# Reworked timing model that places the row-maximum uses among the attention steps

A Trainium2 kernel in raw Bass, reviewed for correctness before it was run.

## The reference

~~~python
import numpy as np
import jax
import jax.numpy as jnp
def _softmax(x, axis=-1):
    return jax.nn.softmax(x, axis=axis)
def _gelu(x):
    return jax.nn.gelu(x, approximate=True)
def _silu(x):
    return jax.nn.silu(x)
def _sigmoid(x):
    return jax.nn.sigmoid(x)
def _layernorm(x, axis=-1, eps=1e-05):
    m = jnp.mean(x, axis=axis, keepdims=True)
    v = jnp.var(x, axis=axis, keepdims=True)
    return (x - m) / jnp.sqrt(v + eps)
def _scatter_add(tgt, idx, src, axis=0):
    return tgt.at[idx].add(src)
def _segment_sum(src, seg, n):
    return jax.ops.segment_sum(src, seg, n)
kernel_name = 'mk_prb_d1_jaxref_r4_9d404d'
def setup_inputs(seed: int=0):
    np.random.seed(seed)
    _w = jnp.asarray
    def _L0_attn_setup():
        import jax, jax.numpy as jnp
        import numpy as np
        B, S, HID = (1, 512, 1024)
        NH, NKV = (32, 8)
        HD = HID // NH
        GROUPS = NH // NKV
        ROPE_THETA = 10000.0
        def _rope_cos_sin(seq_len, head_dim, dtype=jnp.float32):
            inv_freq = 1.0 / ROPE_THETA ** (jnp.arange(0, head_dim, 2, dtype=jnp.float32) / head_dim)
            t = jnp.arange(seq_len, dtype=jnp.float32)
            freqs = jnp.outer(t, inv_freq)
            emb = jnp.concatenate([freqs, freqs], axis=-1)
            return (jnp.cos(emb).astype(dtype), jnp.sin(emb).astype(dtype))
        def _rotate_half(x):
            x1, x2 = jnp.split(x, 2, axis=-1)
            return jnp.concatenate([-x2, x1], axis=-1)
        def _apply_rope(x, cos, sin):
            return x * cos[None, None] + _rotate_half(x) * sin[None, None]
        key = jax.random.key(seed)
        k1, k2, k3, k4, k5 = jax.random.split(key, 5)
        return {'hidden_states': jax.random.normal(k1, (B, S, HID), jnp.float32), 'Wq': jax.random.normal(k2, (NH * HD, HID), jnp.float32) * 0.02, 'Wk': jax.random.normal(k3, (NKV * HD, HID), jnp.float32) * 0.02, 'Wv': jax.random.normal(k4, (NKV * HD, HID), jnp.float32) * 0.02, 'Wo': jax.random.normal(k5, (HID, NH * HD), jnp.float32) * 0.02}
    _L0_attn_in = _L0_attn_setup()
    def _L0_ffn_setup():
        import jax, jax.numpy as jnp
        import numpy as np
        B, S, D, O, E, R = (2, 1024, 1024, 1024, 8, 16)
        TOP_K = 2
        SCALING = 32.0 / 16.0
        key = jax.random.key(seed)
        k = jax.random.split(key, 6)
        x = jax.random.normal(k[0], (B, S, D), dtype=jnp.float32)
        W_base = jax.random.normal(k[1], (O, D), dtype=jnp.float32) * 0.02
        b_base = jax.random.normal(k[2], (O,), dtype=jnp.float32) * 0.02
        W_router = jax.random.normal(k[3], (E, D), dtype=jnp.float32) * 0.01
        lora_A = jax.random.normal(k[4], (E, R, D), dtype=jnp.float32) * (1.0 / np.sqrt(D))
        lora_B = jax.random.normal(k[5], (E, O, R), dtype=jnp.float32) * 0.02
        return {'x': x, 'W_base': W_base, 'b_base': b_base, 'W_router': W_router, 'lora_A': lora_A, 'lora_B': lora_B}
    _L0_ffn_in = _L0_ffn_setup()
    _d = {'L0_attn_hidden_states': _L0_attn_in['hidden_states'], 'L0_attn_Wq': _L0_attn_in['Wq'], 'L0_attn_Wk': _L0_attn_in['Wk'], 'L0_attn_Wv': _L0_attn_in['Wv'], 'L0_attn_Wo': _L0_attn_in['Wo'], 'L0_ffn_W_base': _L0_ffn_in['W_base'], 'L0_ffn_b_base': _L0_ffn_in['b_base'], 'L0_ffn_W_router': _L0_ffn_in['W_router'], 'L0_ffn_lora_A': _L0_ffn_in['lora_A'], 'L0_ffn_lora_B': _L0_ffn_in['lora_B']}
    _x0 = _d['L0_attn_hidden_states']
    _d['L0_attn_hidden_states'] = jax.random.normal(jax.random.fold_in(jax.random.key(seed), 1), (2, 2048, 1024), dtype=_x0.dtype)
    del _x0
    return _d
def reference(L0_attn_hidden_states, L0_attn_Wq, L0_attn_Wk, L0_attn_Wv, L0_attn_Wo, L0_ffn_W_base, L0_ffn_b_base, L0_ffn_W_router, L0_ffn_lora_A, L0_ffn_lora_B):
    def _L0_attn_ref(hidden_states, Wq, Wk, Wv, Wo):
        import jax, jax.numpy as jnp
        import numpy as np
        B, S, HID = (1, 512, 1024)
        NH, NKV = (32, 8)
        HD = HID // NH
        GROUPS = NH // NKV
        ROPE_THETA = 10000.0
        def _rope_cos_sin(seq_len, head_dim, dtype=jnp.float32):
            inv_freq = 1.0 / ROPE_THETA ** (jnp.arange(0, head_dim, 2, dtype=jnp.float32) / head_dim)
            t = jnp.arange(seq_len, dtype=jnp.float32)
            freqs = jnp.outer(t, inv_freq)
            emb = jnp.concatenate([freqs, freqs], axis=-1)
            return (jnp.cos(emb).astype(dtype), jnp.sin(emb).astype(dtype))
        def _rotate_half(x):
            x1, x2 = jnp.split(x, 2, axis=-1)
            return jnp.concatenate([-x2, x1], axis=-1)
        def _apply_rope(x, cos, sin):
            return x * cos[None, None] + _rotate_half(x) * sin[None, None]
        bsz, q_len, _ = hidden_states.shape
        q = (hidden_states @ Wq.T).reshape(bsz, q_len, NH, HD).transpose(0, 2, 1, 3)
        k = (hidden_states @ Wk.T).reshape(bsz, q_len, NKV, HD).transpose(0, 2, 1, 3)
        v = (hidden_states @ Wv.T).reshape(bsz, q_len, NKV, HD).transpose(0, 2, 1, 3)
        cos, sin = _rope_cos_sin(q_len, HD, hidden_states.dtype)
        q = _apply_rope(q, cos, sin)
        k = _apply_rope(k, cos, sin)
        k = jnp.repeat(k, GROUPS, axis=1)
        v = jnp.repeat(v, GROUPS, axis=1)
        scale = 1.0 / jnp.sqrt(jnp.asarray(HD, hidden_states.dtype))
        logits = jnp.einsum('bhqd,bhkd->bhqk', q, k) * scale
        causal = jnp.tril(jnp.ones((q_len, q_len), dtype=bool))
        logits = jnp.where(causal[None, None], logits, jnp.finfo(logits.dtype).min)
        attn = jax.nn.softmax(logits, axis=-1)
        out = jnp.einsum('bhqk,bhkd->bhqd', attn, v)
        out = out.transpose(0, 2, 1, 3).reshape(bsz, q_len, NH * HD)
        return out @ Wo.T
    def _L0_ffn_ref(x, W_base, b_base, W_router, lora_A, lora_B):
        import jax, jax.numpy as jnp
        import numpy as np
        B, S, D, O, E, R = (2, 1024, 1024, 1024, 8, 16)
        TOP_K = 2
        SCALING = 32.0 / 16.0
        d = x.shape[-1]
        n_experts = W_router.shape[0]
        xf = x.reshape(-1, d)
        logits = xf @ W_router.T
        probs = jax.nn.softmax(logits, axis=-1)
        topk_p, topk_i = jax.lax.top_k(probs, TOP_K)
        topk_p = topk_p / jnp.sum(topk_p, axis=-1, keepdims=True)
        w = jnp.sum(jax.nn.one_hot(topk_i, n_experts, dtype=xf.dtype) * topk_p[..., None], axis=1)
        h = jnp.einsum('td,erd->ter', xf, lora_A)
        lora_out = jnp.einsum('ter,eor,te->to', h, lora_B, w) * SCALING
        base = x @ W_base.T + b_base
        return base + lora_out.reshape(x.shape[:-1] + (W_base.shape[0],))
    x = L0_attn_hidden_states
    xn = _layernorm(x, axis=-1)
    x = x + _L0_attn_ref(xn, L0_attn_Wq, L0_attn_Wk, L0_attn_Wv, L0_attn_Wo) + _L0_ffn_ref(xn, L0_ffn_W_base, L0_ffn_b_base, L0_ffn_W_router, L0_ffn_lora_A, L0_ffn_lora_B)
    return x
_drawn_inputs = setup_inputs
def setup_inputs(seed=0):
    import zlib
    import numpy as np
    out = dict(_drawn_inputs(seed))
    spreads = {}
    factors = {'L0_attn_Wq': 5.396, 'L0_attn_Wk': 4.622, 'L0_ffn_b_base': 3.438}
    for name, (base, spread) in spreads.items():
        noise = np.random.default_rng([zlib.crc32(name.encode()), seed]).standard_normal(out[name].shape)
        drawn = base * np.exp(spread * noise) if base else spread * noise
        out[name] = jnp.asarray(drawn.astype(out[name].dtype))
    for name, factor in factors.items():
        out[name] = (out[name] * factor).astype(out[name].dtype)
    return out
~~~

## The kernel before

This version passed the check below.

Parts that the change does not touch are left out, as marked.

~~~python
from contextlib import ExitStack
import concourse.bass as bass
from concourse import mybir
F32 = mybir.dt.float32
F32R = mybir.dt.float32r
BF16 = mybir.dt.bfloat16
U32 = mybir.dt.uint32
ALU = mybir.AluOpType
ACT = mybir.ActivationFunctionType
AX = mybir.AxisListType
P = 128
BATCH, SEQ, HID = 2, 2048, 1024
NH, NKV, HD = 32, 8, 32
GQ = NH // NKV
HALF = HD // 2
EXPERTS, RANK = 8, 16
TOKENS = BATCH * SEQ
TILES = TOKENS // P
KT = HID // P
KVW = NKV * HD
QKVW = HID + 2 * KVW
BANK = 512
QKH = NH + NKV
FT = QKH * HD // P
GROUPS = BATCH * NKV
CH = SEQ // BANK
KTILES = SEQ // P
PER = BANK // P
EPS = 1e-5
SM_SCALE = float(HD) ** -0.5
LORA_SCALE = 2.0
MROW = 3 * HD
KROWS = MROW + 2
ADW = EXPERTS * RANK
ARW = ADW + EXPERTS
class Scope:
    def __init__(self, nc, ctx, tag):
        self.nc, self.ctx, self.tag = nc, ctx, tag
    def sb(self, name, shape, dtype):
        return self.ctx.enter_context(self.nc.sbuf_tensor(f"{self.tag}_{name}", shape, dtype))
    def ps(self, name, shape, dtype=F32):
        return self.ctx.enter_context(self.nc.psum_tensor(f"{self.tag}_{name}", shape, dtype))
    def sem(self, name):
        return self.ctx.enter_context(self.nc.semaphore(f"{self.tag}_{name}"))
# ... lines 45 to 52 left out
def before(n, k):
    return isinstance(n, int) and n < k
def wait_alone(eng, sem, value, waited):
    eng.wait_ge(sem, value)
    eng.sem_inc(waited, 1)
def three_passes(pe, out, sta_hi, sta_lo, mov_hi, mov_lo, first, last):
    pe.matmul(out, sta_hi, mov_hi, start=first, stop=False)
    pe.matmul(out, sta_hi, mov_lo, start=False, stop=False)
    return pe.matmul(out, sta_lo, mov_hi, start=False, stop=last)
def project_qkv(nc, x, wq, wk, wv, rope, ident_d, q_s, k_s, v_s):
    with ExitStack() as ctx:
        s = Scope(nc, ctx, "p1")
        NAT = 4
# ... lines 66 to 116 left out
        NW = len(weights)
        BANKS = QKVW // BANK
# ... lines 119 to 122 left out
        def _(sp):
# ... lines 124 to 136 left out
            def store(n, u):
                toks = bass.ds(n * P, P)
                wait_alone(sp, v_ok, n + 1, waited)
                sp.dma_start(v_s[toks, :], v_t[:, u, :]).then_inc(v_out[u], 16)
                for half, f, ready in ((0, f_hi, fh_ok), (1, f_lo, fl_ok)):
                    wait_alone(sp, ready, n + 1, waited)
                    sp.dma_start(q_s[half, :, toks].rearrange("(f p) t -> p f t", p=P),
                                 f[:, 0:HID // P, :].bitcast(F32)).then_inc(f_out, 16)
                    sp.dma_start(k_s[half, :, toks].rearrange("(f p) t -> p f t", p=P),
                                 f[:, HID // P:FT, :].bitcast(F32)).then_inc(f_out, 16)
            load(2, 0)
            by_pairs(sp, TILES - 4, lambda n, u: (load(n + 3, 1 - u), store(n, u)))
            load(TILES - 1, 1)
            for n in range(TILES - 4, TILES):
# ... lines 151 to 155 left out
        def _(pool):
# ... lines 157 to 170 left out
            def tile(n, u):
                if not (isinstance(n, int) and n == TILES - 1):
                    rstd_of(n + 1, 1 - u)
                rotate(n, u)
            by_pairs(pool, TILES, tile)
        @block.scalar
        def _(act):
# ... lines 178 to 197 left out
            def tile(n, u):
                if not (isinstance(n, int) and n == TILES - 1):
                    x_hi(n + 1, 1 - u)
                if not before(n, 1):
# ... lines 202 to 204 left out
            f_hi_copy(TILES - 1)
        @block.tensor
        def _(pe):
            pe.wait_ge(consts_in, 16)
            for n in range(NW):
                pe.wait_ge(w_in[n % NAT], 16 * (n // NAT + 1))
                if n >= 2:
                    pe.wait_ge(w_hi_ok, n - 1)
                    pe.wait_ge(w_lo_ok, n - 1)
                for k in range(KT):
                    mm = pe.transpose(w_ps[n % 2][:, k * P:(k + 1) * P], w_nat[:, n % NAT, k * P:(k + 1) * P], ident[:])
                mm.then_inc(w_tp, 1)
            def turn_x(n, u):
                pe.wait_ge(xn_ok, n + 1)
                if before(n, 1):
                    pe.wait_ge(w_hi_ok, NW)
                    pe.wait_ge(w_lo_ok, NW)
                else:
                    pe.wait_ge(xh_ok, n)
                    pe.wait_ge(xl_ok, n)
                for k in range(KT):
                    mm = pe.transpose(tp[:, k * P:(k + 1) * P], x_t[:, u, k * P:(k + 1) * P], ident[:])
                mm.then_inc(tp_ok, 1)
            def products(n, u, c):
                if c == 0:
                    pe.wait_ge(xh_ok, n + 1)
                    pe.wait_ge(xl_ok, n + 1)
                if not before(n, 1):
                    pe.wait_ge(cs_ok, BANKS * (n - 1) + c + 1)
                    if c == BANKS - 1:
                        pe.wait_ge(v_ok, n)
                cols = slice(c * BANK, (c + 1) * BANK)
                for k in range(KT):
                    mm = three_passes(pe, qkv[:, cols], xt_hi[:, u, k, :], xt_lo[:, u, k, :],
                                      w_hi[:, k, cols], w_lo[:, k, cols], k == 0, k == KT - 1)
                mm.then_inc(mm_ok, 1)
            def turn_f(n):
                pe.wait_ge(rot_ok, n + 1)
                if not before(n, 1):
                    pe.wait_ge(fh_ok, n)
                    pe.wait_ge(fl_ok, n)
                for f in range(FT):
                    mm = pe.transpose(ft[:, f * P:(f + 1) * P], rot[:, f * P:(f + 1) * P], ident[:])
                mm.then_inc(ft_ok, 1)
            turn_x(0, 0)
            def tile(n, u):
                products(n, u, 0)
                if not (isinstance(n, int) and n == TILES - 1):
                    turn_x(n + 1, 1 - u)
                products(n, u, 1)
                if not before(n, 1):
                    turn_f(n - 1)
                products(n, u, 2)
            by_pairs(pe, TILES, tile)
            turn_f(TILES - 1)
        @block.vector
        def _(dve):
            for n, (_, _, col) in enumerate(weights):
                dve.wait_ge(w_hi_ok, n + 1)
                dve.tensor_tensor(w_lo[:, :, col:col + P], w_ps[n % 2].rearrange("p (k c) -> p k c", k=KT),
                                  w_hi[:, :, col:col + P].bitcast(F32), ALU.subtract).then_inc(w_lo_ok, 1)
            def normalise(n, u):
                dve.wait_ge(x_in[u], 8 * (n - u) + 16)
                for c in range(HID // BANK):
                    dve.bn_stats(bn[:, u, c, :], x_t[:, u, c * BANK:(c + 1) * BANK]).then_inc(bn_ok, 1)
                wait_alone(dve, bn_ok, 2 * n + 2, waited)
                dve.bn_aggr(mean_var[:, u, :], bn[:, u].rearrange("p c s -> p (c s)")).then_inc(agg_ok, 1)
                dve.wait_ge(agg_ok, n + 1)
                dve.wait_ge(rstd_ok, n + 1)
                dve.tensor_scalar(x_t[:, u, :], x_t[:, u, :], mean_var[:, u, 0:1], rstd[:, u:u + 1],
                                  ALU.subtract, ALU.mult).then_inc(xn_ok, 1)
            def x_lo(n, u):
                dve.wait_ge(xh_ok, n + 1)
                dve.tensor_tensor(xt_lo[:, u].rearrange("p k c -> p (k c)"), tp[:],
                                  xt_hi[:, u].rearrange("p k c -> p (k c)").bitcast(F32),
                                  ALU.subtract).then_inc(xl_ok, 1)
            def rotary(n, u, c):
                h0, h1 = heads_in[c]
                dve.wait_ge(mm_ok, BANKS * n + c + 1)
                if c == 0 and not before(n, 1):
                    dve.wait_ge(rot_ok, n)
                q = qkv[:, h0 * HD:h1 * HD].rearrange("p (h d) -> p h d", d=HD)
                table = rope_t[:, bass.ds(n, 1), :]
                wide = lambda a, b: table[:, :, a:b].broadcast_to([P, h1 - h0, b - a])
                dve.tensor_tensor(by_cos[:, h0:h1, :], q, wide(0, HD), ALU.mult)
                dve.tensor_tensor(by_sin[:, h0:h1, 0:HALF], q[:, :, HALF:HD], wide(HD, HD + HALF), ALU.mult)
                dve.tensor_tensor(by_sin[:, h0:h1, HALF:HD], q[:, :, 0:HALF], wide(HD + HALF, 2 * HD),
                                  ALU.mult).then_inc(cs_ok, 1)
            def f_lo_sub(n):
                dve.wait_ge(fh_ok, n + 1)
                dve.tensor_tensor(f_lo[:].rearrange("p f c -> p (f c)"), ft[:, 0:FT * P],
                                  f_hi[:].rearrange("p f c -> p (f c)").bitcast(F32), ALU.subtract).then_inc(fl_ok, 1)
            normalise(0, 0)
            x_lo(0, 0)
            dve.wait_ge(rope_in, 16)
            def tile(n, u):
                if not (isinstance(n, int) and n == TILES - 1):
                    normalise(n + 1, 1 - u)
                rotary(n, u, 0)
                if not (isinstance(n, int) and n == TILES - 1):
                    x_lo(n + 1, 1 - u)
                rotary(n, u, 1)
                if not before(n, 1):
                    f_lo_sub(n - 1)
                rotary(n, u, 2)
            by_pairs(dve, TILES, tile)
            f_lo_sub(TILES - 1)
STEPS = [(c, j) for c in range(CH) for j in range(PER * (c + 1))]
NS = len(STEPS)
LAST = [STEPS.index((c, PER * (c + 1) - 1)) for c in range(CH)]
SLOTS = 6
RING = 3
HEADS = GQ * NS
CHAIN = 6
AHEAD = 11
NP = 8
COL, VEC_COL, VEC_FIXED, VEC_STEP, TURN, NORM, EARLY, LATE = 1 / 2.2, 1.04, 100, 100, 700, 600, 700, 3000
def max_order():
    uses, due = [], []
    for i in range(KTILES):
        for h in range(GQ):
            for c in range(i // PER + 1):
                uses.append(("piece", i, h, c))
                if due and due[0][0] == len(uses):
                    uses.append(("turn", due.pop(0)[1]))
        due.append((len(uses) + CHAIN, i))
    assert len(due) == 1
    return uses + [("turn", KTILES - 1)]
ORDER = max_order()
N_USES = len(ORDER)
N_PIECES = sum(use[0] == "piece" for use in ORDER)
HEAD = ORDER.index(("turn", AHEAD - 1)) + 1
def freed(n):
    if n < RING:
        return ORDER[max(range(n, N_USES, RING))][0], 0
    kind = ORDER[n - RING][0]
    return kind, sum(use[0] == kind for use in ORDER[:n - RING + 1])
def head_freed(k):
    return k - RING + 1 if k >= RING else max(range(k, HEADS, RING)) + 1 - HEADS
def piece_width(use):
    _, i, _, c = use
    return (i % PER + 1) * P if c == i // PER else BANK
def max_schedule():
    uses = [(0, n, ORDER[n]) for n in range(HEAD, N_USES)] + [(1, n, ORDER[n]) for n in range(HEAD)]
    def vector_work(use):
        return piece_width(use) * VEC_COL + VEC_FIXED if use[0] == "piece" else 0
    def tensor_work(t, slot):
        c, j = STEPS[t]
        width = lambda x: BANK - max(0, STEPS[x][1] - PER * STEPS[x][0]) * P
        if slot in (2, 4):
            return GQ * COL * (width(t) if slot == 4 else sum(width(x) for x in SUMMED.get(t, [])))
        return width((t + 1) % NS) * COL
    slots = [(t, slot) for t in range(NS) for slot in range(SLOTS)]
    todo, total = sum(vector_work(use) for _, _, use in uses), sum(tensor_work(*x) for x in slots)
    free = {HEAD - k: 0 for k in range(1, RING + 1)}
    schedule, now, vector, done, passed, staged = {}, 0, 0, 0, 0, {}
    k = HEAD
    for x in slots:
        if x[0] - 3 in LAST and x[1] < 4:
            vector = max(vector, now) + NORM
        while uses:
            nxt, n, use = uses[0]
            work = vector_work(use)
            late = todo * passed / total - done - work
            ready = free[k - RING]
            if use[0] == "turn":
                ready = max(ready, staged.get(use[1], 0))
            if x != slots[-1] and (late < -EARLY or (ready > now and late < LATE)):
                break
            now = max(now, ready)
            if use[0] == "piece":
                now += piece_width(use) * COL
                vector = max(vector, now) + work
                free[k] = vector
                if use[2] == GQ - 1 and use[3] == use[1] // PER:
                    staged[use[1]] = vector + 3 * VEC_STEP
                    vector += VEC_STEP
            else:
                now += BANK * COL
                free[k] = now + TURN
            done += work
            k += 1
            schedule.setdefault(x, []).append(uses.pop(0))
        passed += tensor_work(*x)
        now += tensor_work(*x)
    assert not uses, len(uses)
    for (t, _), here in schedule.items():
        for nxt, _, use in here:
            if use[0] == "turn" and nxt == 0:
                assert t + 1 < STEPS.index((use[1] // PER, 0)), "turned in time for its chunk"
    return schedule
def sum_schedule():
    added, summed = {}, {}
    for c in range(CH):
        for j in range(0, PER * (c + 1), PER):
            t = STEPS.index((c, j))
            if c == CH - 1 and j == PER * c:
                for k in range(PER):
                    summed.setdefault(t + k + 1, []).append(t + k)
                continue
            whole = j < PER * c
            for k in range(1, PER):
                added[t + k] = t
            summed.setdefault(t + 5 + whole, []).append(t)
    return added, summed
ADDED, SUMMED = sum_schedule()
USES = max_schedule()
SUM_ORDER = [(n, x) for n in sorted(SUMMED) for x in SUMMED[n]]
ADDS = sorted(ADDED)
N_V = NS + 1
LOADS = 7
def attention(nc, q_s, k_s, v_s, ident_d, mask_d, o_s):
    with ExitStack() as ctx:
        s = Scope(nc, ctx, "p2")
        ident = s.sb("ident", [P, P], F32)
        identr = s.sb("identr", [P, P], F32R)
        identb = s.sb("identb", [P, P], BF16)
        masks_f = s.sb("masks_f", [P, 2, P], F32)
        masks = s.sb("masks", [P, 2, P], BF16)
        ones = s.sb("ones", [P, HD], F32)
        q_st = [s.sb(f"q_st{u}", [P, GQ, SEQ], F32R) for u in range(2)]
        k_st = [s.sb(f"k_st{u}", [P, SEQ], F32R) for u in range(2)]
        v_st = [s.sb(f"v_st{u}", [P, KTILES, HD], F32) for u in range(2)]
        probs = s.sb("probs", [P, NP, GQ, BANK], F32)
        mx = s.sb("mx", [P, 2, GQ, CH], F32)
        neg_max = s.sb("neg_max", [P, 2, GQ], F32)
        stage = s.sb("stage", [P, 2, GQ, KROWS], F32R)
        o_raw = s.sb("o_raw", [P, BANK], F32)
        sum_t = s.sb("sum_t", [P, BANK], F32)
        recip_t = s.sb("recip_t", [P, BANK // HD], F32)
        recip = s.sb("recip", [P, BANK], F32)
        o_n = s.sb("o_n", [P, 2, BANK], F32)
        o_hi = s.sb("o_hi", [P, 2, BANK], F32R)
        o_lo = s.sb("o_lo", [P, 2, BANK], F32R)
        st = s.ps("st", [P, RING, BANK])
        sm = s.ps("sm", [P, RING, BANK])
        o_ps = s.ps("o", [P, BANK])
        sum_ps = s.ps("sum", [P, BANK])
        consts_in = s.sem("consts_in")
        waited = s.sem("waited")
        set_ok = s.sem("set_ok")
        cast_ok = s.sem("cast_ok")
        loaded = [[s.sem(f"loaded{u}{c}") for c in range(CH)] for u in range(2)]
        sm_ok = s.sem("sm_ok")
        piece_used = s.sem("piece_used")
        turn_used = s.sem("turn_used")
        m_ok = s.sem("m_ok")
        stage_ok = s.sem("stage_ok")
        st_ok = s.sem("st_ok")
        p_ok = s.sem("p_ok")
        v_ok = s.sem("v_ok")
        add_ok = s.sem("add_ok")
        o_left = s.sem("o_left")
        sum_left = s.sem("sum_left")
        recip_ok = s.sem("recip_ok")
        norm_ok = s.sem("norm_ok")
        oh_ok = s.sem("oh_ok")
        ol_ok = s.sem("ol_ok")
        o_out = [s.sem("o_out0"), s.sem("o_out1")]
        def by_groups(eng, body):
            with eng.Fori(0, GROUPS // 2 - 1) as i:
                body(2 * i, 0, True)
                body(2 * i + 1, 1, True)
            body(GROUPS - 2, 0, True)
            body(GROUPS - 1, 1, False)
        def probs_of(g, t):
            return HEADS * g + GQ * (t + 1) + RING
        def steps_done(g, t):
            return N_V * g + t + 1 + NP
        block = ctx.enter_context(nc.Block())
        @block.sync
        def _(sp):
            sp.dma_start(ident[:], ident_d).then_inc(consts_in, 16)
            sp.dma_start(masks_f[:], mask_d).then_inc(consts_in, 16)
            def load(g, u):
                for c in range(CH):
                    cols = slice(c * BANK, (c + 1) * BANK)
                    batch, kv = g // NKV, g % NKV
                    toks = bass.ds(batch * SEQ + c * BANK, BANK)
                    for row, half in ((0, 0), (HD, 0), (2 * HD, 1)):
                        src = q_s[half, bass.ds(kv * P, P), toks].rearrange("(h d) t -> d h t", d=HD)
                        sp.dma_start(q_st[u][row:row + HD, :, cols].bitcast(F32), src).then_inc(loaded[u][c], 16)
                    for row, half in ((0, 0), (HD, 1), (2 * HD, 0)):
                        sp.dma_start(k_st[u][row:row + HD, cols].bitcast(F32),
                                     k_s[half, bass.ds(kv * HD, HD), toks]).then_inc(loaded[u][c], 16)
                    sp.dma_start(v_st[u][:, c * PER:(c + 1) * PER, :],
                                 v_s[toks, bass.ds(kv * HD, HD)].rearrange("(j p) d -> p j d", p=P)
                                 ).then_inc(loaded[u][c], 16)
            load(0, 0)
            def body(g, u, more):
                if more:
                    wait_alone(sp, v_ok, N_V * g + NP, waited)
                    load(g + 1, 1 - u)
                for c in range(CH):
                    batch, kv = g // NKV, g % NKV
                    toks = bass.ds(batch * SEQ + c * BANK, BANK)
                    for half, o, ready in ((0, o_hi, oh_ok), (1, o_lo, ol_ok)):
                        wait_alone(sp, ready, CH * g + c + 1 + 2 * half, waited)
                        sp.dma_start(o_s[half, bass.ds(kv * P, P), toks],
                                     o[:, c % 2, :].bitcast(F32)).then_inc(o_out[c % 2], 16)
            by_groups(sp, body)
# ... lines 506 to 508 left out
        def _(pool):
# ... lines 510 to 526 left out
            def body(g, u, more):
                for t in range(NS):
                    if t in ADDED:
                        c, j = STEPS[t]
                        q0 = max(0, j - PER * c) * P
                        total = probs[:, ADDED[t] % NP, :, q0:BANK]
                        k = len(ADDS) * g + ADDS.index(t)
                        pool.wait_ge(p_ok, probs_of(g, t))
                        if t == ADDED[t] + 1:
                            pool.wait_ge(v_ok, steps_done(g, ADDED[t]))
                        else:
                            pool.wait_ge(add_ok, k)
                        pool.tensor_tensor(total, total, probs[:, t % NP, :, q0:BANK], ALU.add).then_inc(add_ok, 1)
                    if t - 6 in LAST:
                        halves(g, LAST.index(t - 6))
                halves(g, CH - 1)
            by_groups(pool, body)
        @block.scalar
        def _(act):
            act.sem_inc(p_ok, RING)
            act.sem_inc(turn_used, 1)
            def turned(g, u, n, use):
                i = use[1]
                act.wait_ge(sm_ok, N_USES * g + n + 1)
                act.activation(q_st[u][MROW:KROWS, :, i * P:(i + 1) * P],
                               sm[MROW:KROWS, n % RING, :].rearrange("r (h q) -> r h q", h=GQ),
                               ACT.Copy).then_inc(turn_used, 1)
            for n, use in enumerate(ORDER[:HEAD]):
                if use[0] == "turn":
                    turned(0, 0, n, use)
            def body(g, u, more):
                def turns(t, slots):
                    for slot in slots:
                        for nxt, n, use in USES.get((t, slot), []):
                            if use[0] == "turn" and (more or not nxt):
                                turned(g + nxt, (u + nxt) % 2, n, use)
                for t, (c, j) in enumerate(STEPS):
                    q0 = max(0, j - PER * c) * P
                    for h in range(GQ):
                        if t:
                            turns(t - 1, [[0], [1], [2, 3], [4, 5]][h])
                        if h == 3 and t - 1 in LAST:
                            act.wait_ge(v_ok, steps_done(g, t - 1))
                            act.wait_ge(norm_ok, CH * g + LAST.index(t - 1))
                            act.activation(o_raw[:], o_ps[:], ACT.Copy).then_inc(o_left, 1)
                        k = GQ * t + h
                        act.wait_ge(st_ok, HEADS * g + k + 1)
                        if h == 0:
                            act.wait_ge(v_ok, steps_done(g, t - 2))
                        act.activation(probs[:, t % NP, h, q0:BANK], st[:, k % RING, q0:BANK], ACT.Exp,
                                       scale=SM_SCALE).then_inc(p_ok, 1)
                turns(NS - 1, range(SLOTS))
            by_groups(act, body)
        @block.tensor
        def _(pe):
            pe.sem_inc(v_ok, NP)
# ... lines 583 to 585 left out
            def use_bank(g, u, n, use):
                at = n % RING
                kind, count = freed(n)
                if kind == "piece":
                    pe.wait_ge(piece_used, 2 * N_PIECES * g + 2 * count + 1)
                else:
                    pe.wait_ge(turn_used, KTILES * g + count + 1)
                if use[0] == "piece":
                    _, i, h, c = use
                    if i % PER == 0 and h == 0 and c == 0:
                        pe.wait_ge(loaded[u][i // PER], 8 * LOADS * (g - u) + 16 * LOADS)
                    diagonal = c == i // PER
                    w = piece_width(use)
                    mm = pe.matmul(sm[:, at, 0:w], q_st[u][0:MROW, h, i * P:(i + 1) * P],
                                   k_st[u][0:MROW, c * BANK:c * BANK + w], start=True, stop=not diagonal)
                    if diagonal:
                        mm = pe.matmul(sm[:, at, w - P:w], identb[:], masks[:, 0, :], start=False, stop=True)
                else:
                    i = use[1]
                    pe.wait_ge(stage_ok, KTILES * g + i + 1)
                    for h in range(GQ):
                        mm = pe.transpose(sm[0:KROWS, at, h * P:(h + 1) * P].bitcast(F32R),
                                          stage[:, i % 2, h, :], identr[:])
                mm.then_inc(sm_ok, 1)
            def logits(g, u, t, h):
                c, j = STEPS[t]
                k, q0 = GQ * t + h, max(0, j - PER * c) * P
                if j == 0 and h == 0:
                    pe.wait_ge(turn_used, KTILES * g + PER * (c + 1) + 1)
                pe.wait_ge(p_ok, HEADS * g + head_freed(k) + RING)
                masked = j >= PER * c
                mm = pe.matmul(st[:, k % RING, q0:BANK], k_st[u][0:KROWS, j * P:(j + 1) * P],
                               q_st[u][0:KROWS, h, c * BANK + q0:(c + 1) * BANK], start=True, stop=not masked)
                if masked:
                    mm = pe.matmul(st[:, k % RING, q0:q0 + P], identb[:], masks[:, 1, :], start=False, stop=True)
                mm.then_inc(st_ok, 1)
            def weigh(t, out, sta, first, last):
                c, j = STEPS[t]
                q0 = max(0, j - PER * c) * P
                for h in range(GQ):
                    mm = pe.matmul(out[h * HD:(h + 1) * HD, q0:BANK], sta, probs[:, t % NP, h, q0:BANK],
                                   start=first, stop=last)
                return mm
            def sums(g, at):
                for t in SUMMED.get(at, []):
                    c = STEPS[t][0]
                    mine = [x for _, x in SUM_ORDER if STEPS[x][0] == c]
                    if t == mine[0]:
                        pe.wait_ge(sum_left, CH * g + c + 1)
                    into = [k for k, x in enumerate(ADDS) if ADDED[x] == t]
                    if into:
                        pe.wait_ge(add_ok, len(ADDS) * g + into[-1] + 1)
                    mm = weigh(t, sum_ps, ones[:], t == mine[0], t == mine[-1])
                return mm if SUMMED.get(at) else None
            for n, use in enumerate(ORDER[:HEAD]):
                use_bank(0, 0, n, use)
            for h in range(GQ):
                logits(0, 0, 0, h)
            def body(g, u, more):
                def max_pass(t, slot):
                    for nxt, n, use in USES.get((t, slot), []):
                        if more or not nxt:
                            use_bank(g + nxt, (u + nxt) % 2, n, use)
                def next_logits(t, h):
                    if t + 1 < NS:
                        logits(g, u, t + 1, h)
                    elif more:
                        logits(g + 1, 1 - u, 0, h)
                for t, (c, j) in enumerate(STEPS):
                    for h in range(2):
                        max_pass(t, h)
# ... lines 657 to 663 left out
                    if j == 0:
                        pe.wait_ge(o_left, CH * g + c + 1)
                    weigh(t, o_ps, v_st[u][:, j, :], j == 0, j == PER * (c + 1) - 1).then_inc(v_ok, 1)
                    max_pass(t, 5)
                    next_logits(t, 3)
                sums(g, NS).then_inc(v_ok, 1)
            by_groups(pe, body)
        @block.vector
        def _(dve):
            dve.sem_inc(piece_used, 1)
# ... lines 674 to 680 left out
            def max_of(g, i):
                m, at = KTILES * g + i, i % 2
                pieces = ORDER.index(("piece", i, GQ - 1, i // PER))
                pieces = sum(use[0] == "piece" for use in ORDER[:pieces + 1])
                def largest():
                    dve.wait_ge(piece_used, 2 * N_PIECES * g + 2 * pieces + 1)
                    dve.tensor_reduce(neg_max[:, at, :], mx[:, at, :, 0:i // PER + 1], AX.X, ALU.max,
                                      negate=True).then_inc(m_ok, 1)
                def high():
                    dve.wait_ge(m_ok, 2 * m + 1)
                    dve.tensor_copy(stage[:, at, :, MROW], neg_max[:, at, :]).then_inc(m_ok, 1)
                def low():
                    dve.wait_ge(m_ok, 2 * m + 2)
                    dve.tensor_tensor(stage[:, at, :, MROW + 1], neg_max[:, at, :],
                                      stage[:, at, :, MROW].bitcast(F32), ALU.subtract).then_inc(stage_ok, 1)
                return [largest, high, low]
            def take(g, n, use, chain):
                if use[0] == "turn":
                    return
                _, i, h, c = use
                dve.wait_ge(sm_ok, N_USES * g + n + 1)
                w = piece_width(use)
                dve.tensor_reduce(mx[:, i % 2, h, c:c + 1], sm[:, n % RING, 0:w], AX.X, ALU.max).then_inc(piece_used, 2)
                if chain:
                    chain.pop(0)()
                if (h, c) == (GQ - 1, i // PER):
                    chain += max_of(g, i)
                    if i == KTILES - 1:
                        while chain:
                            chain.pop(0)()
            chain = []
            for n, use in enumerate(ORDER[:HEAD]):
                take(0, n, use, chain)
            assert not chain
            def normalise(g, c):
                n = CH * g + c
                blocks = sum_t[:].rearrange("p (b k) -> p b k", k=HD)
                def turn():
                    dve.wait_ge(v_ok, N_V * (g + 1) + NP if c == CH - 1 else steps_done(g, LAST[c] + 2))
                    dve.transpose(sum_t[:], sum_ps[:]).then_inc(sum_left, 1)
                def invert():
# ... lines 722 to 727 left out
                def scale():
# ... lines 729 to 731 left out
                    dve.tensor_tensor(o_n[:, c % 2, :], o_raw[:], recip[:], ALU.mult).then_inc(norm_ok, 1)
                return [turn, invert, turn_back, scale]
            def body(g, u, more):
                chain = []
                for t in range(NS):
                    if t - 3 in LAST:
                        norm = normalise(g, LAST.index(t - 3))
                    for slot in range(SLOTS):
                        if t - 3 in LAST and norm:
                            norm.pop(0)()
                        for nxt, n, use in USES.get((t, slot), []):
                            if more or not nxt:
                                take(g + nxt, n, use, chain)
                assert not chain
                dve.wait_ge(v_ok, steps_done(g, NS - 1))
                dve.wait_ge(norm_ok, CH * g + CH - 1)
                dve.tensor_copy(o_raw[:], o_ps[:]).then_inc(o_left, 1)
# ... lines 749 to 751 left out
def output(nc, x, wo, wb, bias, w_router, lora_a, lora_b, ident_d, iota_d, o_s, out):
    with ExitStack() as ctx:
# ... lines 754 to 795 left out
        NAT = len(nat)
# ... lines 797 to 823 left out
        GATE_STEPS = 8
# ... lines 825 to 828 left out
        NW = len(weights)
# ... lines 830 to 832 left out
        def _(sp):
# ... lines 834 to 845 left out
            def load(n, u):
                toks = bass.ds(n * P, P)
                if before(n, 2):
                    sp.wait_ge(w_tp, max(range(n, NW, NAT)) + 1)
                else:
                    wait_alone(sp, tp_ok, n - 1, waited)
                    sp.wait_ge(acc_ok, n - 1)
# ... lines 853 to 860 left out
            load(1, 1)
            by_pairs(sp, TILES - 2, lambda n, u: (load(n + 2, u), store(n, u)))
            store(TILES - 2, 0)
            store(TILES - 1, 1)
# ... lines 865 to 883 left out
        def _(act):
# ... lines 885 to 897 left out
            def tile(n, u):
                act.wait_ge(gap_ok, n + 1)
                act.activation(e_gap[:], gap[:], ACT.Exp).then_inc(e_ok, 1)
                if not (isinstance(n, int) and n == TILES - 1):
                    x_hi(n + 1, 1 - u)
                act.wait_ge(ht_ok, n + 1)
# ... lines 904 to 906 left out
            by_pairs(act, TILES, tile)
        @block.tensor
        def _(pe):
            pe.wait_ge(consts_in, 48)
# ... lines 911 to 925 left out
            def turn_x(n, u):
                pe.wait_ge(xn_ok, n + 1)
                if before(n, 1):
                    pe.wait_ge(w_hi_ok, NW + 1)
                else:
                    pe.wait_ge(xh_ok, n)
                    pe.wait_ge(xl_ok, n)
# ... lines 933 to 944 left out
            def tile(n, u):
# ... lines 946 to 956 left out
                half_products(n, u, 0)
                if not (isinstance(n, int) and n == TILES - 1):
                    turn_x(n + 1, 1 - u)
                pe.wait_ge(hg_ok, n + 1)
# ... lines 961 to 969 left out
            by_pairs(pe, TILES, tile)
        @block.vector
        def _(dve):
            dve.wait_ge(consts_in, 48)
# ... lines 974 to 994 left out
            def route(n):
# ... lines 996 to 1002 left out
                then(dve.tensor_copy(logit[:], ar[:, ADW:ARW]))
                then(dve.max(out=top[:], in_=logit[:]))
                dve.tensor_tensor(gap[:], top[:, 1:2], top[:, 0:1], ALU.subtract).then_inc(gap_ok, 1)
                then(dve.max_index(out=at[:], in_max=top[:], in_values=logit[:]))
# ... lines 1007 to 1016 left out
                dve.tensor_tensor(hg[:].rearrange("p (e r) -> p e r", e=EXPERTS),
                                  ar[:, 0:ADW].rearrange("p (e r) -> p e r", e=EXPERTS),
                                  gates[:].unsqueeze(2).broadcast_to([P, EXPERTS, RANK]),
                                  ALU.mult).then_inc(hg_ok, 1)
                assert step == GATE_STEPS
            def finish(n, u):
                dve.wait_ge(acc_ok, n + 1)
# ... lines 1024 to 1026 left out
            def tile(n, u):
                if not before(n, 1):
                    finish(n - 1, 1 - u)
                route(n)
                if not (isinstance(n, int) and n == TILES - 1):
                    normalise(n + 1, 1 - u)
                    x_lo(n + 1, 1 - u)
            by_pairs(dve, TILES, tile)
            finish(TILES - 1, 1)
def build(nc, ins, out):
    def scratch(name, shape):
        return nc.dram_tensor(name, shape, F32, kind="Internal").ap()
# ... lines 1039 to 1049 left out
def constants():
# ... lines 1051 to 1057 left out
    return {
        "rope": np.ascontiguousarray(np.tile(row, (BATCH, 1)).reshape(TILES, P, 2 * HD).transpose(1, 0, 2)),
        "ident": np.eye(P, dtype=np.float32),
        "masks": np.stack([hidden, hidden.T], axis=1).astype(np.float32),
        "iota": np.tile(np.arange(EXPERTS, dtype=np.float32), (P, 1)),
    }
def kernel(**inputs):
# ... lines 1065 to 1069 left out
    for name, value in {**inputs, **constants()}.items():
        a = np.ascontiguousarray(value)
        arrays[f"in_{name}"] = a
        ins[name] = nc.dram_tensor(f"in_{name}", a.shape, mybir.dt.from_np(a.dtype), kind="ExternalInput").ap()
    out = nc.dram_tensor("out_dram", (BATCH, SEQ, HID), F32, kind="ExternalOutput").ap()
    build(nc, ins, out)
    r = run_bass_kernel_spmd(nc, [arrays], core_ids=[0])
    return r.results[0]["out_dram"]
~~~

## The change

The attention phase computes row maxima for upcoming query tiles in the gaps of the current group's logits, sums and weighing, and `max_schedule` decides at build time which slot receives each use. The change gives that planner a fuller model, with separate clocks for the Tensor, Scalar and Vector engines, a hop cost between engines, and the time at which each exponential releases its logits bank. When the Tensor engine would wait for an exponential anyway, a use may be placed further ahead as filler (`FILLER` instead of `EARLY`). The emitted instructions, semaphores and use order stay as they were; only the slot of each use moves.

~~~diff
--- before.py
+++ after.py
@@ -317,9 +317,10 @@
 HEADS = GQ * NS
 CHAIN = 6
 AHEAD = 11
 NP = 8
-COL, VEC_COL, VEC_FIXED, VEC_STEP, TURN, NORM, EARLY, LATE = 1 / 2.2, 1.04, 100, 100, 700, 600, 700, 3000
+COL, VEC_COL, ACT_COL, VEC_FIXED, ACT_FIXED, HOP, NORM = 1 / 2.4, 1.04, 0.83, 80, 60, 60, 600
+EARLY, FILLER, LATE = 700, 2000, 3000
 def max_order():
     uses, due = [], []
     for i in range(KTILES):
         for h in range(GQ):
@@ -345,50 +346,57 @@
     _, i, _, c = use
     return (i % PER + 1) * P if c == i // PER else BANK
 def max_schedule():
     uses = [(0, n, ORDER[n]) for n in range(HEAD, N_USES)] + [(1, n, ORDER[n]) for n in range(HEAD)]
+    slots = [(t, slot) for t in range(NS) for slot in range(SLOTS)]
+    width = [BANK - max(0, j - PER * c) * P for c, j in STEPS]
     def vector_work(use):
         return piece_width(use) * VEC_COL + VEC_FIXED if use[0] == "piece" else 0
     def tensor_work(t, slot):
-        c, j = STEPS[t]
-        width = lambda x: BANK - max(0, STEPS[x][1] - PER * STEPS[x][0]) * P
         if slot in (2, 4):
-            return GQ * COL * (width(t) if slot == 4 else sum(width(x) for x in SUMMED.get(t, [])))
-        return width((t + 1) % NS) * COL
-    slots = [(t, slot) for t in range(NS) for slot in range(SLOTS)]
+            return GQ * COL * (width[t] if slot == 4 else sum(width[x] for x in SUMMED.get(t, [])))
+        return width[(t + 1) % NS] * COL
     todo, total = sum(vector_work(use) for _, _, use in uses), sum(tensor_work(*x) for x in slots)
+    tensor = scalar = vector = done = passed = 0
     free = {HEAD - k: 0 for k in range(1, RING + 1)}
-    schedule, now, vector, done, passed, staged = {}, 0, 0, 0, 0, {}
-    k = HEAD
+    exp = [0] * (HEADS + GQ)
+    staged, schedule, k = {}, {}, HEAD
     for x in slots:
-        if x[0] - 3 in LAST and x[1] < 4:
-            vector = max(vector, now) + NORM
+        t, slot = x
+        head = GQ * (t + 1) + {0: 0, 1: 1, 3: 2, 5: 3}.get(slot, 0)
+        needs = {2: 0, 4: exp[GQ * t + 3]}.get(slot, exp[head - RING])
+        if t - 3 in LAST and slot < 4:
+            vector = max(vector, tensor) + NORM
         while uses:
-            nxt, n, use = uses[0]
+            use = uses[0][2]
             work = vector_work(use)
             late = todo * passed / total - done - work
-            ready = free[k - RING]
-            if use[0] == "turn":
-                ready = max(ready, staged.get(use[1], 0))
-            if x != slots[-1] and (late < -EARLY or (ready > now and late < LATE)):
+            ready = max(free[k - RING], staged.get(use[1], 0) if use[0] == "turn" else 0)
+            waits = needs > tensor + VEC_FIXED
+            if x != slots[-1] and (late < -(FILLER if waits else EARLY) or
+                                   (ready > (needs if waits else tensor) and late < LATE)):
                 break
-            now = max(now, ready)
+            tensor = max(tensor, ready)
             if use[0] == "piece":
-                now += piece_width(use) * COL
-                vector = max(vector, now) + work
-                free[k] = vector
+                tensor += piece_width(use) * COL
+                vector = max(vector, tensor + HOP) + work
+                free[k] = vector + HOP
                 if use[2] == GQ - 1 and use[3] == use[1] // PER:
-                    staged[use[1]] = vector + 3 * VEC_STEP
-                    vector += VEC_STEP
+                    staged[use[1]] = vector + 3 * 2 * VEC_FIXED
+                    vector += 3 * VEC_FIXED
             else:
-                now += BANK * COL
-                free[k] = now + TURN
+                tensor += BANK * COL
+                scalar = max(scalar, tensor + HOP) + BANK * ACT_COL + ACT_FIXED
+                free[k] = scalar + HOP
             done += work
             k += 1
             schedule.setdefault(x, []).append(uses.pop(0))
-        passed += tensor_work(*x)
-        now += tensor_work(*x)
-    assert not uses, len(uses)
+        tensor = max(tensor, needs) + tensor_work(t, slot)
+        passed += tensor_work(t, slot)
+        if slot not in (2, 4):
+            scalar = max(scalar, tensor + HOP) + width[(t + 1) % NS] * ACT_COL + ACT_FIXED
+            exp[head] = scalar + HOP
+    assert not uses
     for (t, _), here in schedule.items():
         for nxt, _, use in here:
             if use[0] == "turn" and nxt == 0:
                 assert t + 1 < STEPS.index((use[1] // PER, 0)), "turned in time for its chunk"
~~~

## The check

The check is the build for the chip, then a run in the instruction-level simulator with its race detector on. The run must end, and the outputs must be finite and agree with the reference within bounds. The ways it can end:

A. it passes
B. a data race: two accesses to the same memory (SBUF, PSUM or DRAM) that nothing orders, a PSUM bank conflict among them
C. a semaphore race: a wait that different increments can meet, or an increment or clear that is not ordered with a wait and can change what the wait sees
D. deadlock or hang: instructions wait on each other for ever, whether the build finds the cycle, the simulator stops, or the run times out
E. NaN or inf turns up in an output or on the way
F. wrong values: finite, but they differ from the reference by more than the check allows
G. a read of memory that was never written or still holds another tile's data, or an access out of bounds
H. the build refuses the kernel: no space, an operand or instruction that the hardware rules do not allow, or a check of the builder such as low-precision accumulation
I. the chip stops the program with an error

## The review, before the run

The diff touches only constants and `max_schedule`. Its product is `USES`, a map from `(t, slot)` to uses popped in `ORDER` sequence. The question is whether every legal placement is safe, and whether this planner builds.

**Python.** Seven names take seven values. `exp` has `HEADS + GQ` entries; the largest `head` is `GQ*NS + 3` and the smallest `head - RING` is 1, so both are in range. `free` is seeded for `HEAD-3..HEAD-1`. `SUMMED` exists before the call. `VEC_STEP` and `TURN` are gone, and no shown line still uses them.

**Turn deadline assertion** (the place that deserves the least trust). A use is forced once `late >= LATE`, so lag is bounded at 3000 ns of Vector work whatever the engine clocks say.
- `todo` is 69632·1.04 + 160·80, about 85,200. Total Tensor work is 1268 units of 128 columns; `COL` cancels in the ratio.
- Turn 11 follows about 6,950 of work, so it is forced at a target of 9,950, near 148 units. Slot (10,5) stands at 299 units.
- Turn 15 follows about 39,700 of work, so it is forced at a target of 42,700, near 635 units. Step 21 begins at about 636 units, and step 22 is the last one allowed. The assertion holds.
- Next-group turns are not asserted. Turn 3 comes at about 48,800 of work, forced by about 51,800 (61%), long before step 39's `next_logits`. The last slot takes any remainder.

**PSUM ring `sm`.** The Tensor engine writes; Vector reads pieces and Scalar reads turns. `use_bank` waits on `freed(n)`, which depends on `ORDER` and not on slots. For the next group's first three uses it waits for all pieces or all turns of the old group. Safe.

**Scalar against Tensor order.** Scalar runs `turns(t - 1, [[0], [1], [2, 3], [4, 5]][h])` before exponential `(t, h)`. Logits `(t, h)` are issued in slots 0, 1, 3 and 5 of step t-1. Whatever Scalar must finish before a turn comes from an earlier Tensor slot, so several turns in one slot cannot close a cycle. At step 39 the trailing `turns(NS - 1, range(SLOTS))` precede exponential (g+1,0,0), and `max_pass(39,5)` precedes the logits that wait for it.

**Vector against Tensor order.** Vector takes uses in the same slot order. Its normalisation at step LAST+3 waits for `steps_done(g, LAST[c] + 2)`, a weighing that the Tensor engine issues one step earlier. The `o_left` copy that its scaling needs comes from Scalar step LAST+1. Neither needs a later Tensor use. The end-of-group normalisation waits for `sums(g, NS)`, which follows the last `max_pass`, whose takes Vector has already consumed.

**Stage and maxima.** `stage[:, i % 2]` is rewritten for i+2 only after a take waits for `sm_ok` of pieces that follow turn i in `ORDER`. The three chain steps of tiles 0 to 14 need three pieces, all before the turn because of `CHAIN = 6`; those of tile 15 run at once after its last piece, ahead of its turn. Both `assert not chain` checks depend on `ORDER` and still hold.

**q_st, k_st, v_st.** Turned rows 96–97 are disjoint from the rows pieces read and DMA loads. Logits wait on `turn_used`. Loads for g+1 wait for `v_ok` at `N_V*g + NP`. Earlier next-group placement only waits longer on `loaded`; i=12 stays in its own group, so the load counts keep their meaning.

**Counts.** Each use is emitted once per group, so `sm_ok` gains `N_USES`, `piece_used` gains `2*N_PIECES` and `turn_used` gains `KTILES`, as the waits expect. The last group skips `nxt` uses on all three engines alike.

**Probs, sums, output.** Their waits do not use `USES`.

**Numerics.** The operations, operands and accumulation order of every result are unchanged. No new read of unwritten memory appears.

The model's accuracy affects speed alone. The remaining doubt is a dependency in the omitted lines, chiefly the normalisation and Pool waits.

A 0.94, B 0.01, C 0.01, D 0.02, E 0.002, F 0.005, G 0.003, H 0.009, I 0.001.
Forecast: A.

## The result

The version passed the check.

## Why

The change alters only `max_schedule` and its constants, whose product is the slot map `USES`. The kernel before it passed the same check. Correctness therefore rests on two things: the planner must build, and every placement it can emit must keep the order that the waits assume.

**Order of uses.** `schedule.setdefault(x, []).append(uses.pop(0))` always takes the head of the list, so uses leave in `ORDER` sequence whatever the clocks say. The bank ring waits on `freed(n)`, a function of `ORDER` alone, and `sm_ok`, `piece_used` and `turn_used` count uses, not slots. Had the planner picked a ready use from further down the list, the counts that the readers and `freed(n)` wait for could have been met by other uses, or not met in time.

**One map, three readers.** Tensor, Scalar and Vector all walk `USES.get((t, slot), [])` and apply the same test on `more` and `nxt`. Scalar runs `turns(t - 1, [[0], [1], [2, 3], [4, 5]][h])` before exponential `(t, h)`, which matches the slots 0, 1, 3 and 5 that the planner assigns to those logits. If Scalar ran the exponential first, it would wait for logits that stand after the turn in Tensor's code. Tensor, holding a later use of that slot, could be waiting for `turn_used`.

**Turns in time.** Logits of a chunk wait for `turn_used` at `KTILES * g + PER * (c + 1) + 1`. A turn placed after those logits in Tensor's code would never be reached. For the current group an assertion guards this. For the next group nothing does; in the planner, the forcing clause `late < LATE` is what is sure to keep turns 0 to 3 ahead of the logits in slot 0 of step 39.
- Turn 11 is forced near 148 of 1268 work units; slot (10,5) stands at 299.
- Turn 15 is forced by the start of step 21 (636 units); step 22 is the last allowed.
- Next-group turn 3 follows about 48,550 of Vector work and is forced at about 60% of the Tensor work.

`late` is measured in planned work, and `COL` cancels in `passed / total`, so an error in the new clocks cannot stretch this lag. `FILLER` only relaxes the other side and lets uses run further ahead. Dropping `late < LATE` would remove the bound: a late turn would trip the assertion in its own group, or deadlock if it were one of turns 0 to 3 of the next. Not run.

**Running ahead.** A use placed early meets its own waits. A turn waits for `stage_ok`, whose three chain steps ride on pieces earlier in `ORDER`. A next-group piece waits for `loaded`. Its load on the sync engine comes after the stores of group g-1 and after a wait for `v_ok` at `N_V * g + NP`. Both finish with group g-1, so neither needs a use placed in the slots of group g.

**Build details.** `exp` has `HEADS + GQ`, or 164, entries and the largest `head` is 163; a list of `HEADS` entries would fail on an index at step 39. The escape `x != slots[-1]` empties the list, so `assert not uses` holds.

**Not settled.** The result does not show which slots were chosen, whether any use moved, or whether the kernel became faster. Some consumer lines are left out, among them part of Tensor's step body; the change does not touch them.

## On a chip

No run on a chip is shown. The planner's `COL` of 1/2.4 assumes the full Tensor clock, while the Trainium skill's page "TensorE: Matmul & The Clock Gate" gives 1.2 GHz when cold and 1.95 GHz once three cores of a die run dense matmuls, so the planned overlap may not appear there. By the code, such an error moves time and not results, since the hand-overs of the uses in the lines shown are semaphore waits.

## The review in hindsight

The review was right. The deciding step was to see that `USES` is the only product of the change, and then to ask what each reader assumes about it: `ORDER` sequence, the same slot on three engines, and turns ahead of their logits. It bounded the turns with numbers from `late >= LATE`, not from the planner's new clocks. The bound therefore holds even if the timing model is wrong. It also noticed that the assertion skips the next group, and worked turn 3 out separately; it counted six pieces of tile 4 before that turn where `ORDER` has five (48,800 for about 48,550), which does not change the conclusion.

One step was too short. "Earlier next-group placement only waits longer on `loaded`" comes after the `v_ok` wait is named, but it leaves open whether the load can wait for those uses through the stores that stand before it. The sync engine's code closes it: `load(g + 1, 1 - u)` follows only the stores of group g-1 and `wait_alone(sp, v_ok, N_V * g + NP, waited)`, and Vector, Pool and Tensor satisfy these with the end of group g-1, before any use placed in the slots of group g is needed.

## What to carry to other kernels

When a change touches only a build-time scheduler, list what the emitted code assumes of its output (order, agreement between engines, deadlines) and check each for every placement it can give, not for the one it is expected to give. Look for the clause that bounds lateness and test whether it depends on the timing estimates. A deadline assertion may cover only some cases; compute the uncovered ones by hand.
